# A change to a kernel

A Trainium2 kernel in raw Bass. Each change is traced through the code before it is run; then its result is given, and at the end why.

## The inputs

From the reference program:

~~~python
kernel_name = 'mk_gps_d1_gnn_r8_8e0326'
~~~

The reference program's inputs, by name, type and shape:

~~~text
x: float32 [384, 1024]
src: int32 [6528]
dst: int32 [6528]
edge_type_5: int32 [6528]
L0_gnn_edge_type_weights: float32 [4]
L0_gnn_wq: float32 [1024, 1024]
L0_gnn_bq: float32 [1024]
L0_gnn_wk: float32 [1024, 1024]
L0_gnn_bk: float32 [1024]
L0_gnn_wv: float32 [1024, 1024]
L0_gnn_bv: float32 [1024]
L0_gnn_wiq: float32 [1024, 1024]
L0_gnn_biq: float32 [1024]
L0_gnn_wik: float32 [1024, 1024]
L0_gnn_bik: float32 [1024]
L0_gnn_wiv: float32 [1024, 1024]
L0_gnn_biv: float32 [1024]
L0_gnn_wo: float32 [1024, 1024]
L0_gnn_bo: float32 [1024]
L0_mix_Wqkv: float32 [1024, 3072]
L0_mix_W1: float32 [64, 64]
L0_mix_b1: float32 [64]
L0_mix_W2: float32 [64, 1]
L0_mix_b2: float32 [1]
L0_mix_Wout: float32 [1024, 1024]
L0_mix_bout: float32 [1024]
L0_ffn_q_node_w: float32 [15, 1024]
L0_ffn_q_node_b: float32 [15]
L0_ffn_q_w1: float32 [16, 1024, 64]
L0_ffn_q_b1: float32 [16, 64]
L0_ffn_q_w2: float32 [16, 64, 1024]
L0_ffn_q_b2: float32 [16, 1024]
L0_ffn_k_node_w: float32 [15, 1024]
L0_ffn_k_node_b: float32 [15]
L0_ffn_k_w1: float32 [16, 1024, 64]
L0_ffn_k_b1: float32 [16, 64]
L0_ffn_k_w2: float32 [16, 64, 1024]
L0_ffn_k_b2: float32 [16, 1024]
L0_ffn_v_node_w: float32 [15, 1024]
L0_ffn_v_node_b: float32 [15]
L0_ffn_v_w1: float32 [16, 1024, 64]
L0_ffn_v_b1: float32 [16, 64]
L0_ffn_v_w2: float32 [16, 64, 1024]
L0_ffn_v_b2: float32 [16, 1024]
~~~

## The kernel

This version passes the check below. Parts that the changes do not touch are left out, as marked.

~~~python
from contextlib import ExitStack
import concourse.bass as bass
from concourse import mybir
F32 = mybir.dt.float32
F32R = mybir.dt.float32r
BF16 = mybir.dt.bfloat16
I32 = mybir.dt.int32
ALU = mybir.AluOpType
ACT = mybir.ActivationFunctionType
AX_X = mybir.AxisListType.X
P = 128
N = 384
D = 1024
NT = N // P
KT = D // P
MB = 256
GROUPS = D // MB
DH = 64
HG = MB // DH
E = 6528
ET = E // P
LEAVES = 16
EPS = 1e-5
BIG = 1e30
# ... lines 25 to 31 stand in the diff
U_OUT = U_MIX + 3 * GROUPS
U_FFN = U_OUT + 2 * GROUPS
UNITS = U_FFN + 6 * GROUPS
LN_FILLS = KT
PRE = LN_FILLS
class Index:
    def __init__(self, base, it=None, step=0):
        self.base, self.it, self.step = base, it, step
    def __add__(self, k):
        return Index(self.base + k, self.it, self.step)
    def value(self, times=1, plus=0):
        fixed = self.base * times + plus
        return fixed if self.it is None else self.it * (self.step * times) + fixed
# ... lines 45 to 52 left out
        self.eng, self.sem, self.n, self.it, self.per = eng, sem, 0, None, 0
    def begin(self, it, per):
        self.base, self.it, self.per = self.n, it, per
    def end(self, turns):
        assert self.n - self.base == self.per, (self.n - self.base, self.per)
        self.n, self.it = self.base + self.per * turns, None
    def done(self, ins):
        self.n += 1
        ins.then_inc(self.sem, 1)
        self.eng.wait_ge(self.sem, self.n if self.it is None else self.it * self.per + self.n)
def fill_of(n):
    late = n.base >= U_FFN
    return Index(2 * n.base + PRE + (LN_FILLS if late else 0), n.it, 2 * n.step)
def t_gnn(g, h, t):
    return Index(12 * g.base + 3 * h + t, g.it, 12 * g.step)
T_MIX0 = 12 * GROUPS
def t_mix(g, k):
    return Index(T_MIX0 + 14 * g.base + k, g.it, 14 * g.step)
T_FFN0 = T_MIX0 + 14 * GROUPS
def pv_gnn(g, h):
    return Index(4 * g.base + h, g.it, 4 * g.step)
PV_MIX0 = 4 * GROUPS
def pv_mix(g, k):
    return Index(PV_MIX0 + 6 * g.base + k, g.it, 6 * g.step)
PV_NODE = PV_MIX0 + 6 * GROUPS
PV_SEL = PV_NODE + 1
def s_of(kind, g, h, t):
    return Index((0 if kind == "gnn" else 12 * GROUPS) + 12 * g.base + 3 * h + t, g.it, 12 * g.step)
# ... lines 81 to 83 left out
def program(nc, x, wstream, ecols, pp_in, consts, w1m, w2m, bo, bout, nodes, b2, out):
    with ExitStack() as ctx:
        def sb(name, shape, dt):
            return ctx.enter_context(nc.sbuf_tensor(name, shape, dt))
        def region(name, kib, *layouts):
            made = []
            for layout in layouts:
                with ExitStack() as s:
                    made.append([s.enter_context(nc.sbuf_tensor(n, sh, dt)) for n, sh, dt in layout])
            sb(name, [P, int(kib * 256)], F32)
            return made
        def sem(name):
            return ctx.enter_context(nc.semaphore(name))
        ident = sb("ident", [P, P], F32)
        pp = sb("pp", [P, PP], F32)
# ... lines 99 to 116 stand in the diff
                "region_heads", 18,
                [("onehot", [P, 2, 4, 2, N], BF16), ("iota_row", [P, N], F32), ("escale", [P, ET], F32),
# ... lines 119 to 121 left out
                [("q_hi", [P, 2, N], F32R), ("q_lo", [P, 2, N], F32R), ("k_hi", [P, 2, N], F32R),
                 ("k_lo", [P, 2, N], F32R), ("v_hi", [P, NT, MB], F32R), ("v_lo", [P, NT, MB], F32R)],
                [("h_lo", act3, F32R), ("b2_hi0", [LEAVES, MB], F32R), ("b2_lo0", [LEAVES, MB], F32R),
# ... lines 125 to 132 stand in the diff
            [("p_ring", [P, PR, N], F32), ("pT_hi", [P, NT, N], F32R), ("pT_lo", [P, NT, N], F32R)],
            [("x1", [P, NT, D], F32), ("b2_raw", [LEAVES, 3, D], F32)])
        (mask8,), (w1_raw, w1_hi, w1_lo, hid, w2bd, row_e), (neg_leaf, nsel, h_tmp, dec, lev1, lev2, lev3, sel) = region(
            "region_mask", 6.5, [("mask8", [P, NT, N], F32)],
            [("w1_raw", [P, P], F32), ("w1_hi", [P, P], F32R), ("w1_lo", [P, P], F32R), ("hid", [P, 2, N], F32),
             ("w2bd", [P, 2, HG], F32), ("row_e", [HG, N], F32)],
            [("neg_leaf", [P, D], BF16), ("nsel", [P, N], BF16), ("h_tmp", [P, N], F32),
             ("dec", [P, NT, 3, LEAVES], F32), ("lev1", [P, NT * 3, 2], F32), ("lev2", [P, NT * 3, 4], F32),
             ("lev3", [P, NT * 3, 8], F32), ("sel", [P, NT * 3, LEAVES], F32)])
        small = sb("small", [P, 160], F32)
        nbias, esum, rsum = small[:, 0:PR], small[:, PR:2 * PR], small[:, 2 * PR:3 * PR]
        alpha, nalpha = small[:, 18:30], small[:, 30:42]
        rowneg, rowsum, rowinv = (small[:, c:c + 1] for c in range(42, 45))
# ... lines 146 to 152 stand in the diff
        g_bank = [bank(f"g_bank{i}") for i in range(2)]
        s_bank = [bank(f"s_bank{i}") for i in range(3)]
        t_bank = [bank(f"t_bank{i}") for i in range(2)]
        o_bank = bank("o_bank")
        x_in, small_in, late_in = sem("x_in"), sem("small_in"), sem("late_in")
        w1_in, x1_in, bias_in = sem("w1_in"), sem("x1_in"), sem("bias_in")
# ... lines 159 to 161 left out
        g_full = sem("g_full")
        g_hi = sem("g_hi")
        g_free = sem("g_free")
        s_full = sem("s_full")
# ... lines 166 to 168 left out
        t_full, t_hi = sem("t_full"), sem("t_hi")
        t_free = sem("t_free")
        o_full = sem("o_full")
        o_free = sem("o_free")
# ... lines 173 to 177 left out
        ln_v, ln_a = sem("ln_v"), sem("ln_a")
        hid_ready = sem("hid_ready")
        row_v, row_a_sem = sem("row_v"), sem("row_a_sem")
        w1_ready = sem("w1_ready")
        split_done = sem("split_done")
# ... lines 183 to 187 left out
        out_ready, out_done = sem("out_ready"), sem("out_done")
        dve_step, act_step, pool_step = sem("dve_step"), sem("act_step"), sem("pool_step")
# ... lines 190 to 195 stand in the diff
                sp.dma_start(raw[:, s, :], wstream[s]).then_inc(raw_in[s], 16)
            with sp.Fori(1, UNITS // 2) as i:
# ... lines 198 to 201 left out
            for t in range(NT):
                sp.wait_ge(out_ready, 2 * (t + 1))
                sp.dma_start(out[t * P:(t + 1) * P, :], out_sb[:, t, :]).then_inc(out_done, 16)
# ... lines 205 to 267 left out
        def _(act):
# ... lines 269 to 275 left out
            def split_hi(n):
                s = n.slot(2)
                act.wait_ge(raw_in[s], n.turn(2).value(16, 16))
                if not (n.it is None and n.base < 2):
                    act.wait_ge(g_full, fill_of(n + -1).value())
                nc.scalar.activation(flat(w_hi[s][:, :, :]), raw[:, s, :], ACT.Copy).then_inc(w_hi_ready, 1)
            def take_T(n, hi, tile, bias, func=ACT.Identity, tiles=(0, 1)):
                for m in tiles:
                    f = fill_of(n) + m
                    act.wait_ge(g_full, f.value(1, 1))
# ... lines 286 to 291 left out
                    ins.then_inc(g_hi, 1)
            def take_N(n, half, hi, cols):
                act.wait_ge(g_full, (fill_of(n) + half).value(1, 1))
                t0, nt = (0, 2) if half == 0 else (2, 1)
                nc.scalar.activation(hi[:, t0:t0 + nt, cols],
                                     g_bank[half][:, 0:nt * MB].rearrange("p (t m) -> p t m", m=MB),
                                     ACT.Copy).then_inc(g_hi, 1)
# ... lines 299 to 305 stand in the diff
            def exps(kind, g, h):
                for t in range(NT):
# ... lines 308 to 311 left out
                    if kind == "gnn":
                        ins = nc.scalar.activation(tile, tile, ACT.Exp, bias=nbias[:, s:s + 1], scale=-1.0,
                                                   accum_out=esum[:, s:s + 1])
# ... lines 315 to 319 left out
            def take_pT(tile_of):
                for t in range(NT):
                    f = tile_of(t)
                    act.wait_ge(t_full, f.value(1, 1))
                    nc.scalar.activation(pT_hi[:, :, t * P:(t + 1) * P],
                                         t_bank[f.slot(2)][:, 0:N].rearrange("p (m n) -> p m n", n=P),
                                         ACT.Copy).then_inc(t_hi, 1)
            def take_o(dst, g, h, o):
                act.wait_ge(o_full, o.value(1, 1))
                r = DH * (h % 2)
                nc.scalar.activation(dst[r:r + DH, bass.ds(g.value(2, h // 2), 1), :].rearrange("p a n -> p (a n)"),
                                     o_bank[r:r + DH, 0:N], ACT.Copy).then_inc(o_free, 1)
            act.wait_ge(soft_v, 1)
            nc.scalar.activation(wtmp, wtmp, ACT.Exp, scale=-1.0).then_inc(soft_a, 1)
# ... lines 334 to 338 left out
            with act.Fori(0, 6) as it:
                for s in range(2):
# ... lines 341 to 402 stand in the diff
            take_norm(fill_of(Index(U_FFN)).value() - LN_FILLS)
# ... lines 404 to 406 left out
            def second_bias(f, n, cols):
                s = n.slot(2)
                nc.scalar.activation(b2_hi[s][:, :], b2_raw[:, f, cols], ACT.Copy).then_inc(b2_hi_ready, 1)
            act.wait_ge(x1_in, 64)
            for f in range(3):
                act.wait_ge(o_full, PV_SEL + f + 1)
                nc.scalar.activation(selT[:, :], o_bank[0:LEAVES, 0:N], ACT.Copy).then_inc(selT_ready, 1)
# ... lines 414 to 431 left out
            for t in range(NT):
                q = S_FFN0 + t
                act.wait_ge(e_in, q + 1)
                nc.scalar.activation(pf_ring[:, t, :], s_bank[q % 3][:, 0:N], ACT.Exp, bias=nbias[:, t:t + 1],
                                     scale=FFN_SCALE, accum_out=esum[:, t:t + 1]).then_inc(e_done, 1)
            for t in range(NT):
                act.wait_ge(t_full, T_FFN0 + t + 1)
                nc.scalar.activation(pTf_hi[:, :, t * P:(t + 1) * P],
                                     t_bank[t % 2][:, 0:N].rearrange("p (m n) -> p m n", n=P),
                                     ACT.Copy).then_inc(t_hi, 1)
        @block.vector
        def _(dve):
# ... lines 444 to 450 stand in the diff
             .then_inc(key_ready, 1)
            etw = pp[:, C_ETW:C_ETW + 4]
            V.scalar_tensor_tensor(wtmp, etw, -1.0, etw, ALU.mult, ALU.max).then_inc(soft_v, 1)
            dve.wait_ge(soft_a, 1)
            V.tensor_scalar(wtmp, wtmp, 1.0, None, ALU.add).then_inc(soft_v, 1)
# ... lines 456 to 477 left out
            def split_lo(n):
                s = n.slot(2)
                dve.wait_ge(w_hi_ready, n.value(1, 1))
                V.tensor_tensor(flat(w_lo[s][:, :, :]), raw[:, s, :], flat(w_hi[s][:, :, :]), ALU.subtract) \
                 .then_inc(w_lo_ready, 1)
# ... lines 483 to 485 left out
            def take_T(n, hi, lo, tile, bias, tiles=(0, 1)):
                for m in tiles:
# ... lines 488 to 490 left out
                    at = bass.ds(tile.value(1, m), 1)
# ... lines 492 to 497 left out
                    ins.then_inc(g_free, 1)
            def take_N(n, half, hi, lo, cols):
                g_hi_wait(fill_of(n) + half)
                t0, nt = (0, 2) if half == 0 else (2, 1)
# ... lines 502 to 513 stand in the diff
                dve.wait_ge(ln_a, n + 1)
                own.done(V.tensor_tensor(ntmp, rstd, rstd, ALU.mult))
# ... lines 516 to 518 left out
                for t in range(NT):
                    last = V.tensor_scalar(nat[:, t, :], src[:, t, :], mv[:, t, 0:1], rstd[:, t:t + 1],
                                           ALU.subtract, ALU.mult)
                last.then_inc(ln_v, 1)
# ... lines 523 to 529 stand in the diff
                own.done(V.reciprocal(rsum[:, slot:slot + 1], esum[:, slot:slot + 1]))
                V.tensor_scalar(ring[:, slot, :], ring[:, slot, :], rsum[:, slot:slot + 1], None, ALU.mult) \
                 .then_inc(p_ready, 1)
            def scores(kind, g, h):
                waiting = []
                for t in range(NT):
                    q = s_of(kind, g, h, t)
                    s = q.slot(PR)
                    dve.wait_ge(s_full, q.value(1, 1))
                    src = s_bank[q.slot(3)][:, 0:N]
# ... lines 540 to 553 left out
            def take_pT(tile_of):
                for t in range(NT):
                    f = tile_of(t)
                    dve.wait_ge(t_hi, f.value(1, 1))
                    cols = slice(t * P, (t + 1) * P)
                    V.tensor_tensor(pT_lo[:, :, cols], t_bank[f.slot(2)][:, 0:N].rearrange("p (m n) -> p m n", n=P),
                                    pT_hi[:, :, cols], ALU.subtract).then_inc(t_free, 1)
# ... lines 561 to 573 left out
            with dve.Fori(0, 6) as it:
                for s in range(2):
                    n = Index(U_QKV + s, it, 2)
                    split_lo(n + 1)
# ... lines 578 to 584 stand in the diff
            dve.wait_ge(mask_full, 1)
# ... lines 586 to 593 left out
            for k in range(1, 4):
                own.done(V.tensor_scalar(term, code, float(k), w8[:, k:k + 1], ALU.is_equal, ALU.mult))
                own.done(V.tensor_tensor(acc, acc, term, ALU.add))
# ... lines 597 to 663 stand in the diff
                    t0, nt = (0, 2) if half == 0 else (2, 1)
# ... lines 665 to 680 stand in the diff
             .then_inc(node_ready, 1)
            take_norm(fill_of(Index(U_FFN)).value() - LN_FILLS)
            dve.wait_ge(o_full, PV_NODE + 1)
# ... lines 684 to 686 left out
            last.then_inc(o_free, 1)
            dve.wait_ge(o_free, 1 + PV_NODE + 1)
# ... lines 689 to 761 left out
        def _(pe):
            mm = nc.tensor.matmul
            def product(out, pairs):
                todo = [(a[i], b[j]) for a, b in pairs for i, j in ((0, 0), (0, 1), (1, 0))]
                for c, (a, b) in enumerate(todo):
                    last = mm(out, a, b, start=c == 0, stop=c == len(todo) - 1)
                return last
            def unit_ready(n):
                pe.wait_ge(w_lo_ready, n.value(1, 1))
            def taken(f):
                pe.wait_ge(g_free, f.value(1, 2))
            def gemm_T(n, src_hi, src_lo, k0=0, tiles=(0, 1), before=None, after=None):
                s = n.slot(2)
                for m in tiles:
# ... lines 776 to 778 left out
                    pe.wait_ge(g_free, f.value(1, 1))
                    out, c = g_bank[m][:, 0:N], slice(m * P, (m + 1) * P)
                    if before:
# ... lines 782 to 788 stand in the diff
                    if after:
                        last = after(m, out)
                    last.then_inc(g_full, 1)
            def gemm_N(n, src_hi, src_lo, k0, half, after=None):
# ... lines 793 to 795 left out
                pe.wait_ge(g_free, (fill_of(n) + half).value(1, 1))
# ... lines 797 to 816 left out
            def head_scores(kind, g, h):
                r = slice(DH * (h % 2), DH * (h % 2) + DH)
                m = h // 2
                for t in range(NT):
                    q = s_of(kind, g, h, t)
                    pe.wait_ge(e_done, q.value(1, 1))
                    c = slice(t * P, (t + 1) * P)
                    product(s_bank[q.slot(3)][:, 0:N],
                            [((q_hi[r, m, c], q_lo[r, m, c]), (k_hi[r, m, :], k_lo[r, m, :]))]).then_inc(s_full, 1)
# ... lines 826 to 834 left out
            def head_out(h, last_tile, o):
                pe.wait_ge(t_free, last_tile.value(1, 3))
                pe.wait_ge(o_free, o.value(1, 1))
                c = slice((h // 2) * P, (h // 2 + 1) * P)
                product(o_bank[:, 0:N], [((v_hi[:, m, c], v_lo[:, m, c]), (pT_hi[:, m, :], pT_lo[:, m, :]))
                                         for m in range(NT)]).then_inc(o_full, 1)
# ... lines 841 to 857 left out
            for t in range(NT):
                mm(s_bank[t][:, 0:N], zeros[:, 0:P], zeros[:, :], start=True, stop=False, skip_group_check=True)
# ... lines 860 to 866 stand in the diff
                    last.then_inc(oh_free, 1)
            pe.wait_ge(oh_ready, 13)
# ... lines 869 to 938 stand in the diff
            pe.wait_ge(o_free, PV_NODE + 1)
# ... lines 940 to 946 stand in the diff
            for f in range(3):
                pe.wait_ge(o_free, PV_SEL + f + 1)
                for t in range(NT):
                    last = nc.tensor.transpose(o_bank[0:LEAVES, t * P:(t + 1) * P], sel[:, 3 * t + f, :], ident[:, :])
                last.then_inc(o_full, 1)
                pe.wait_ge(o_free, PV_SEL + f + 2)
                with pe.Fori(0, 2) as it:
                    for s in range(2):
                        n = Index(U_FFN + 8 * f + s, it, 2)
# ... lines 956 to 962 stand in the diff
                    for s in range(2):
# ... lines 964 to 1008 left out
def kernel(**inputs):
# ... lines 1010 to 1012 left out
    def arr(name):
        return np.asarray(inputs[name])
# ... lines 1015 to 1020 left out
    gnn = {k: arr("L0_gnn_" + k) for k in ("wq", "wk", "wv", "wiq", "wik", "wiv", "wo")}
# ... lines 1022 to 1033 left out
    def wide(v):
        return np.broadcast_to(v.reshape(1, -1), (P, v.size))
    node_b = np.zeros((3, LEAVES), np.float32)
# ... lines 1037 to 1039 left out
        nodes[i, :LEAVES - 1] = arr(f"L0_ffn_{f}_node_w")
    pp = np.concatenate(
# ... lines 1042 to 1048 stand in the diff
                             wide((2.0 ** (4.0 * (np.arange(ET) - 25))).astype(np.float32))], axis=1)
    arrays = {
# ... lines 1051 to 1071 left out
~~~

## The check

Each version is built for the chip and then run in the instruction-level simulator with its race detector on. The run must end, and the outputs must be finite and agree with the reference within bounds. A version can fail by a data race, a semaphore race, a deadlock, NaN or inf, wrong values, a read of memory that it has not written, or a refusal by the build. The simulator fills memory that was never written with NaN and refuses most reads of bytes that still belong to an earlier tile.

## Change 1, to the kernel above

~~~diff
--- before.py
+++ after.py
@@ -25,7 +25,8 @@
 ATT_SCALE = DH ** -0.5
 FFN_SCALE = D ** -0.5
 C_BQKV, C_BIQ, C_BIK, C_BIV, C_B1, C_MB1, C_MB2, C_ETW, C_NB = 0, 24, 32, 40, 48, 72, 73, 74, 78
-PP = C_NB + 48
+C_ZERO = C_NB + 48
+PP = C_ZERO + 2
 U_QKV = 0
 U_GNN = U_QKV + 3 * GROUPS
 U_MIX = U_GNN + 3 * GROUPS
@@ -99,18 +100,20 @@
         raw = sb("raw", [P, 2, KT * MB], F32)
         w_hi = [sb(f"w_hi{s}", [P, KT, MB], F32R) for s in range(2)]
         w_lo = [sb(f"w_lo{s}", [P, KT, MB], F32R) for s in range(2)]
-        xT_hi = sb("xT_hi", [P, KT, N], F32R)
-        xT_lo = sb("xT_lo", [P, KT, N], F32R)
         act3 = [P, KT, N]
-        (qkv_hi, qkv_lo), (oT_hi, oT_lo, o_mix, bo_b, bout_b, node_raw, node_hi, node_lo), \
-            (qf_hi, qf_lo, kf_hi, kf_lo, vf_hi, vf_lo) = region(
-                "region_qkv", 72.5,
-                [("qkv_hi", [P, 3 * KT, N], F32R), ("qkv_lo", [P, 3 * KT, N], F32R)],
-                [("oT_hi", [P, 2 * KT, N], F32R), ("oT_lo", [P, 2 * KT, N], F32R), ("o_mix", act3, F32),
+        T_X, T_Q, T_K, T_V = 0, KT, 2 * KT, 3 * KT
+        pad = [P, KT * N]
+        (act_hi, act_lo), (_, oT_hi, o_mix, _, oT_lo, bo_b, bout_b, node_raw, node_hi, node_lo), \
+            (_, qf_hi, kf_hi, vf_hi, _, qf_lo, kf_lo, vf_lo) = region(
+                "region_act", 96.5,
+                [("act_hi", [P, 4 * KT, N], F32R), ("act_lo", [P, 4 * KT, N], F32R)],
+                [("x_hi_place1", pad, F32), ("oT_hi", [P, 2 * KT, N], F32R), ("o_mix", act3, F32),
+                 ("x_lo_place1", pad, F32), ("oT_lo", [P, 2 * KT, N], F32R),
                  ("bo_b", [P, D], F32), ("bout_b", [P, D], F32), ("node_raw", [P, KT, 48], F32),
                  ("node_hi", [P, KT, 48], F32R), ("node_lo", [P, KT, 48], F32R)],
-                [("qf_hi", act3, F32R), ("qf_lo", act3, F32R), ("kf_hi", act3, F32R), ("kf_lo", act3, F32R),
-                 ("vf_hi", [P, NT, D], F32R), ("vf_lo", [P, NT, D], F32R)])
+                [("x_hi_place2", pad, F32), ("qf_hi", act3, F32R), ("kf_hi", act3, F32R), ("vf_hi", [P, NT, D], F32R),
+                 ("x_lo_place2", pad, F32), ("qf_lo", act3, F32R), ("kf_lo", act3, F32R),
+                 ("vf_lo", [P, NT, D], F32R)])
         (onehot, iota_row, escale, ecol_i, ecol, ekey, edup, eval_, tri, junk, zeros), \
             (q_hi, q_lo, k_hi, k_lo, v_hi, v_lo), (h_lo, b2_hi0, b2_lo0, b2_hi1, b2_lo1, selT), \
             (pf_ring, pTf_hi, pTf_lo) = region(
@@ -125,8 +128,9 @@
                  ("b2_hi1", [LEAVES, MB], F32R), ("b2_lo1", [LEAVES, MB], F32R), ("selT", [LEAVES, N], F32R)],
                 [("pf_ring", [P, NT, N], F32), ("pTf_hi", [P, NT, N], F32R), ("pTf_lo", [P, NT, N], F32R)])
         b2_hi, b2_lo = [b2_hi0, b2_hi1], [b2_lo0, b2_lo1]
-        (nat,), (o_gnn,), (h_hi,), (out_sb,) = region(
-            "region_nat", 12, [("nat", [P, NT, D], F32)], [("o_gnn", act3, F32)], [("h_hi", act3, F32R)],
+        (nat,), (o_gnn,), (y_acc,), (h_hi,), (out_sb,) = region(
+            "region_nat", 12, [("nat", [P, NT, D], F32)], [("o_gnn", act3, F32)], [("y_acc", [P, NT, D], F32)],
+            [("h_hi", act3, F32R)],
             [("out_sb", [P, NT, D], F32)])
         (x_sb,), (p_ring, pT_hi, pT_lo), (x1, b2_raw) = region(
             "region_x", 24, [("x_sb", [P, NT, D], F32)],
@@ -146,7 +150,7 @@
         w8, wtmp, wtmp2 = small[:, 48:52], small[:, 52:56], small[:, 56:60]
         mv = small[:, 60:66].rearrange("p (t c) -> p t c", c=2)
         ve, rec, rstd, ntmp = (small[:, 66 + 3 * i:69 + 3 * i] for i in range(4))
-        stats = small[:, 80:116].rearrange("p (t c) -> p t c", t=NT)
+        stats = small[:, 80:152].rearrange("p (t c) -> p t c", t=NT)
         etmp = sb("etmp", [P, ET], F32)
         def bank(name):
             return ctx.enter_context(nc.psum_tensor(name, [P, 512], F32))
@@ -190,6 +194,8 @@
         block = ctx.enter_context(nc.Block())
         def flat(a):
             return a.rearrange("p a b -> p (a b)")
+        def next_bias(col, s, it):
+            return Index(col + 2, it, 4) if s == 0 else Index(col + 4, it, C_ZERO - (col + 4))
         @block.sync
         def _(sp):
             for s in range(2):
@@ -299,7 +305,7 @@
             def take_norm(fill0):
                 for k in range(KT):
                     act.wait_ge(g_full, fill0 + k + 1)
-                    nc.scalar.activation(xT_hi[:, k, :], g_bank[k % 2][:, 0:N], ACT.Copy).then_inc(g_hi, 1)
+                    nc.scalar.activation(act_hi[:, k, :], g_bank[k % 2][:, 0:N], ACT.Copy).then_inc(g_hi, 1)
             def root(n):
                 act.wait_ge(ln_v, 2 * n + 1)
                 nc.scalar.activation(rstd, rec, ACT.Sqrt).then_inc(ln_a, 1)
@@ -341,62 +347,80 @@
                     n = Index(U_QKV + s, it, 2)
                     split_hi(n + 1)
                     tile = Index(2 * s, it, 4)
-                    take_T(n, qkv_hi, tile, tile + C_BQKV)
+                    take_T(n, act_hi, tile + T_Q, tile + C_BQKV)
+            zero = Index(0)
+            split_hi(Index(U_GNN + 1))
+            take_T(Index(U_GNN), k_hi, zero, Index(C_BIK))
+            split_hi(Index(U_GNN + 2))
+            take_T(Index(U_GNN + 1), q_hi, zero, Index(C_BIQ))
+            def rest_of_group(kind, g, n, t_of, o_of, dst, bias_k, bias_q, with_next=True):
+                take_pT(lambda t: t_of(0, t))
+                take_o(dst, g, 0, o_of(0))
+                exps(kind, g, 2)
+                take_pT(lambda t: t_of(1, t))
+                take_o(dst, g, 1, o_of(1))
+                if with_next:
+                    act.wait_ge(s_full, s_of(kind, g, 3, 2).value(1, 1))
+                    take_T(n + 3, k_hi, zero, bias_k)
+                exps(kind, g, 3)
+                take_pT(lambda t: t_of(2, t))
+                if with_next:
+                    take_T(n + 4, q_hi, zero, bias_q, tiles=(0,))
+                take_o(dst, g, 2, o_of(2))
+                split_hi(n + 5)
+                take_pT(lambda t: t_of(3, t))
             with act.Fori(0, 2) as it:
                 for s in range(2):
                     g = Index(s, it, 2)
                     n = Index(U_GNN + 3 * s, it, 6)
-                    zero = Index(0)
-                    split_hi(n + 1)
-                    take_T(n, k_hi, zero, Index(C_BIK + 2 * s, it, 4))
-                    split_hi(n + 2)
-                    take_T(n + 1, q_hi, zero, Index(C_BIQ + 2 * s, it, 4))
+                    bias_k, bias_q = next_bias(C_BIK, s, it), next_bias(C_BIQ, s, it)
                     exps("gnn", g, 0)
-                    take_N(n + 2, 0, v_hi, slice(0, MB))
                     split_hi(n + 3)
+                    for half in range(2):
+                        take_N(n + 2, half, v_hi, slice(0, MB))
                     exps("gnn", g, 1)
-                    take_N(n + 2, 1, v_hi, slice(0, MB))
-                    for h in range(HG):
-                        take_pT(lambda t: t_gnn(g, h, t))
-                        if h < 2:
-                            exps("gnn", g, h + 2)
-                        take_o(o_gnn, g, h, pv_gnn(g, h))
+                    split_hi(n + 4)
+                    rest_of_group("gnn", g, n, lambda h, t: t_gnn(g, h, t), lambda h: pv_gnn(g, h), o_gnn,
+                                  bias_k, bias_q)
+                    take_T(n + 4, q_hi, zero, bias_q, tiles=(1,))
+                    take_o(o_gnn, g, 3, pv_gnn(g, 3))
             act.wait_ge(w1_in, 96)
             nc.scalar.activation(w1_hi[:, :], w1_raw[:, :], ACT.Copy).then_inc(w1_ready, 1)
-            with act.Fori(0, 2) as it:
+            def hidden(g, m):
+                act.wait_ge(o_full, pv_mix(g, m).value(1, 1))
+                nc.scalar.activation(hid[:, m, :], o_bank[:, 0:N], ACT.Relu,
+                                     bias=pp[:, C_MB1:C_MB1 + 1]).then_inc(o_free, 1)
+            for m in range(2):
+                hidden(Index(0), m)
+            for gi in range(GROUPS):
+                g = Index(gi)
+                n = Index(U_MIX + 3 * gi)
+                more = gi < GROUPS - 1
+                act.wait_ge(row_v, g.value(3, 1))
+                nc.scalar.activation(row_e[:, :], row_e[:, :], ACT.Exp, scale=-1.0).then_inc(t_hi, 1)
+                act.wait_ge(row_v, g.value(3, 2))
+                nc.scalar.activation(row_e[:, :], row_e[:, :], ACT.Exp, bias=rowneg[0:HG, :],
+                                     accum_out=rowsum[0:HG, :]).then_inc(row_a_sem, 1)
+                split_hi(n + 3)
+                take_N(n + 2, 0, v_hi, slice(0, MB))
+                act.wait_ge(t_full, t_mix(g, 1).value(1, 1))
+                nc.scalar.activation(alpha, t_bank[1][:, 0:NT * HG], ACT.Copy).then_inc(t_hi, 1)
+                act.wait_ge(t_hi, t_mix(g, 1).value(1, 1))
+                exps("mix", g, 0)
+                take_N(n + 2, 1, v_hi, slice(0, MB))
+                exps("mix", g, 1)
+                split_hi(n + 4)
+                rest_of_group("mix", g, n, lambda h, t: t_mix(g, 2 + 3 * h + t), lambda h: pv_mix(g, 2 + h), o_mix,
+                              None, None, more)
+                if more:
+                    hidden(g + 1, 0)
+                    take_T(n + 4, q_hi, zero, None, tiles=(1,))
+                take_o(o_mix, g, 3, pv_mix(g, 5))
+                if more:
+                    hidden(g + 1, 1)
+            with act.Fori(0, 3) as it:
                 for s in range(2):
-                    g = Index(s, it, 2)
-                    n = Index(U_MIX + 3 * s, it, 6)
-                    zero = Index(0)
-                    split_hi(n + 1)
-                    take_T(n, k_hi, zero, None)
-                    split_hi(n + 2)
-                    for m in range(2):
-                        take_T(n + 1, q_hi, zero, None, tiles=(m,))
-                        act.wait_ge(o_full, pv_mix(g, m).value(1, 1))
-                        nc.scalar.activation(hid[:, m, :], o_bank[:, 0:N], ACT.Relu,
-                                             bias=pp[:, C_MB1:C_MB1 + 1]).then_inc(o_free, 1)
-                    act.wait_ge(row_v, g.value(3, 1))
-                    nc.scalar.activation(row_e[:, :], row_e[:, :], ACT.Exp, scale=-1.0).then_inc(t_hi, 1)
-                    act.wait_ge(row_v, g.value(3, 2))
-                    nc.scalar.activation(row_e[:, :], row_e[:, :], ACT.Exp, bias=rowneg[0:HG, :],
-                                         accum_out=rowsum[0:HG, :]).then_inc(row_a_sem, 1)
-                    take_N(n + 2, 0, v_hi, slice(0, MB))
-                    act.wait_ge(t_full, t_mix(g, 1).value(1, 1))
-                    nc.scalar.activation(alpha, t_bank[1][:, 0:NT * HG], ACT.Copy).then_inc(t_hi, 1)
-                    act.wait_ge(t_hi, t_mix(g, 1).value(1, 1))
-                    split_hi(n + 3)
-                    exps("mix", g, 0)
-                    take_N(n + 2, 1, v_hi, slice(0, MB))
-                    exps("mix", g, 1)
-                    for h in range(HG):
-                        take_pT(lambda t: t_mix(g, 2 + 3 * h + t))
-                        if h < 2:
-                            exps("mix", g, h + 2)
-                        take_o(o_mix, g, h, pv_mix(g, 2 + h))
-            with act.Fori(0, GROUPS) as it:
-                for s in range(2):
-                    split_hi(Index(U_OUT + s + 1, it, 2))
+                    split_hi(Index(U_OUT + s + 3, it, 2))
             root(1)
             act.wait_ge(bias_in, 48)
             nc.scalar.activation(flat(node_hi[:, :, :]), flat(node_raw[:, :, :]), ACT.Copy).then_inc(node_hi_ready, 1)
@@ -444,7 +468,7 @@
             own = Steps(dve, dve_step)
             V = nc.vector
             for c, (s, k) in enumerate(((g_free, 2), (e_done, 3), (t_free, 2), (o_free, 1), (oh_free, 2))):
-                V.memset(small[:, 150 + c:151 + c], 0.0).then_inc(s, k)
+                V.memset(small[:, 153 + c:154 + c], 0.0).then_inc(s, k)
             dve.wait_ge(small_in, 64)
             own.done(V.tensor_copy(flat(ecol[:, :, :]), flat(ecol_i[:, :, :])))
             V.scalar_tensor_tensor(ekey[:, :], ecol[:, 0, :], float(N), ecol[:, 1, :], ALU.mult, ALU.add) \
@@ -502,12 +526,14 @@
                 V.tensor_tensor(lo[:, t0:t0 + nt, cols], g_bank[half][:, 0:nt * MB].rearrange("p (t m) -> p t m", m=MB),
                                 hi[:, t0:t0 + nt, cols], ALU.subtract).then_inc(g_free, 1)
             def norm(src, n):
+                chunks = 2 if n == 0 else GROUPS
+                if n == 0:
+                    for t in range(NT):
+                        for c in range(2):
+                            last = V.bn_stats(stats[:, t, 6 * c:6 * c + 6], src[:, t, c * 512:(c + 1) * 512])
+                    own.done(last)
                 for t in range(NT):
-                    for c in range(2):
-                        last = V.bn_stats(stats[:, t, 6 * c:6 * c + 6], src[:, t, c * 512:(c + 1) * 512])
-                own.done(last)
-                for t in range(NT):
-                    last = V.bn_aggr(mv[:, t, :], stats[:, t, :])
+                    last = V.bn_aggr(mv[:, t, :], stats[:, t, 0:6 * chunks])
                 own.done(last)
                 own.done(V.tensor_scalar(ve, mv[:, :, 1], EPS, None, ALU.add))
                 V.reciprocal(rec, ve).then_inc(ln_v, 1)
@@ -523,7 +549,7 @@
             def take_norm(fill0):
                 for k in range(KT):
                     g_hi_wait(Index(fill0 + k))
-                    V.tensor_tensor(xT_lo[:, k, :], g_bank[k % 2][:, 0:N], xT_hi[:, k, :], ALU.subtract) \
+                    V.tensor_tensor(act_lo[:, k, :], g_bank[k % 2][:, 0:N], act_hi[:, k, :], ALU.subtract) \
                      .then_inc(g_free, 1)
             def normalise(ring, q, slot):
                 dve.wait_ge(e_done, q.value(1, 4))
@@ -578,7 +604,7 @@
                     dve.wait_ge(oh_free, it * 2 + (s + 1))
                     edge_tiles(s, Index(4 * s, it, 8), 4)
                     tile = Index(2 * s, it, 4)
-                    take_T(n, qkv_hi, qkv_lo, tile, tile + C_BQKV)
+                    take_T(n, act_hi, act_lo, tile + T_Q, tile + C_BQKV)
             dve.wait_ge(oh_free, 13)
             edge_tiles(0, Index(48), ET - 48)
             split_lo(Index(U_GNN + 1))
@@ -597,67 +623,84 @@
             for t in range(NT):
                 last = V.copy_predicated(mask8[:, t, :], s_bank[t][:, 0:N].bitcast(I32), acc[:, t, :])
             last.then_inc(mask_ready, 1)
+            zero = Index(0)
+            take_T(Index(U_GNN), k_hi, k_lo, zero, Index(C_BIK))
+            split_lo(Index(U_GNN + 2))
+            take_T(Index(U_GNN + 1), q_hi, q_lo, zero, Index(C_BIQ))
+            def rest_of_group(kind, g, n, t_of, bias_k, bias_q, with_next=True):
+                take_pT(lambda t: t_of(0, t))
+                split_lo(n + 4)
+                if not with_next:
+                    keep_N(n + 3)
+                scores(kind, g, 2)
+                take_pT(lambda t: t_of(1, t))
+                if with_next:
+                    take_T(n + 3, k_hi, k_lo, zero, bias_k)
+                scores(kind, g, 3)
+                take_pT(lambda t: t_of(2, t))
+                if with_next:
+                    take_T(n + 4, q_hi, q_lo, zero, bias_q, tiles=(0,))
+                split_lo(n + 5)
+                take_pT(lambda t: t_of(3, t))
+            def keep_N(n):
+                cols = slice((n.base - U_OUT) * MB, (n.base - U_OUT + 1) * MB)
+                for half in range(2):
+                    dve.wait_ge(g_full, (fill_of(n) + half).value(1, 1))
+                    t0, nt = (0, 2) if half == 0 else (2, 1)
+                    V.tensor_copy(y_acc[:, t0:t0 + nt, cols],
+                                  g_bank[half][:, 0:nt * MB].rearrange("p (t m) -> p t m", m=MB)).then_inc(g_free, 1)
             with dve.Fori(0, 2) as it:
                 own.begin(it, 2 * 12)
                 for s in range(2):
                     g = Index(s, it, 2)
                     n = Index(U_GNN + 3 * s, it, 6)
-                    zero = Index(0)
-                    take_T(n, k_hi, k_lo, zero, Index(C_BIK + 2 * s, it, 4))
-                    split_lo(n + 2)
-                    take_T(n + 1, q_hi, q_lo, zero, Index(C_BIQ + 2 * s, it, 4))
+                    bias_k, bias_q = next_bias(C_BIK, s, it), next_bias(C_BIQ, s, it)
                     scores("gnn", g, 0)
-                    take_N(n + 2, 0, v_hi, v_lo, slice(0, MB))
                     split_lo(n + 3)
+                    for half in range(2):
+                        take_N(n + 2, half, v_hi, v_lo, slice(0, MB))
                     scores("gnn", g, 1)
-                    take_N(n + 2, 1, v_hi, v_lo, slice(0, MB))
-                    for h in range(HG):
-                        take_pT(lambda t: t_gnn(g, h, t))
-                        if h < 2:
-                            scores("gnn", g, h + 2)
-                    split_lo(n + 4)
+                    rest_of_group("gnn", g, n, lambda h, t: t_gnn(g, h, t), bias_k, bias_q)
+                    take_T(n + 4, q_hi, q_lo, zero, bias_q, tiles=(1,))
                 own.end(2)
             dve.wait_ge(w1_ready, 1)
             V.tensor_tensor(w1_lo[:, :], w1_raw[:, :], w1_hi[:, :], ALU.subtract).then_inc(w1_ready, 1)
-            with dve.Fori(0, 2) as it:
-                own.begin(it, 2 * (24 + 2))
-                for s in range(2):
-                    g = Index(s, it, 2)
-                    n = Index(U_MIX + 3 * s, it, 6)
-                    zero = Index(0)
-                    take_T(n, k_hi, k_lo, zero, None)
-                    split_lo(n + 2)
-                    take_T(n + 1, q_hi, q_lo, zero, None)
-                    dve.wait_ge(t_full, t_mix(g, 0).value(1, 1))
-                    V.tensor_scalar(row_e[:, :], t_bank[0][0:HG, 0:N], pp[0:HG, C_MB2:C_MB2 + 1], -80.0,
-                                    ALU.add, ALU.max).then_inc(row_v, 1)
-                    dve.wait_ge(t_hi, t_mix(g, 0).value(1, 1))
-                    V.tensor_scalar(row_e[:, :], row_e[:, :], 1.0, None, ALU.add).then_inc(t_free, 1)
-                    dve.wait_ge(t_free, t_mix(g, 0).value(1, 3))
-                    own.done(V.reciprocal(row_e[:, :], row_e[:, :]))
-                    V.reduce_max(rowneg[0:HG, :], row_e[:, :], AX_X, negate=True).then_inc(row_v, 1)
-                    dve.wait_ge(row_a_sem, g.value(1, 1))
-                    own.done(V.reciprocal(rowinv[0:HG, :], rowsum[0:HG, :]))
-                    V.tensor_scalar(row_e[:, :], row_e[:, :], rowinv[0:HG, :], ATT_SCALE, ALU.mult, ALU.mult) \
-                     .then_inc(row_v, 1)
-                    take_N(n + 2, 0, v_hi, v_lo, slice(0, MB))
-                    dve.wait_ge(t_hi, t_mix(g, 1).value(1, 1))
-                    V.tensor_scalar(nalpha, t_bank[1][:, 0:NT * HG], -1.0, None, ALU.mult).then_inc(t_free, 1)
-                    dve.wait_ge(t_free, t_mix(g, 1).value(1, 3))
-                    split_lo(n + 3)
-                    scores("mix", g, 0)
-                    take_N(n + 2, 1, v_hi, v_lo, slice(0, MB))
-                    scores("mix", g, 1)
-                    for h in range(HG):
-                        take_pT(lambda t: t_mix(g, 2 + 3 * h + t))
-                        if h < 2:
-                            scores("mix", g, h + 2)
-                    split_lo(n + 4)
-                own.end(2)
-            dve.wait_ge(x1_in, 64)
+            for gi in range(GROUPS):
+                g = Index(gi)
+                n = Index(U_MIX + 3 * gi)
+                more = gi < GROUPS - 1
+                dve.wait_ge(t_full, t_mix(g, 0).value(1, 1))
+                V.tensor_scalar(row_e[:, :], t_bank[0][0:HG, 0:N], pp[0:HG, C_MB2:C_MB2 + 1], -80.0,
+                                ALU.add, ALU.max).then_inc(row_v, 1)
+                dve.wait_ge(t_hi, t_mix(g, 0).value(1, 1))
+                V.tensor_scalar(row_e[:, :], row_e[:, :], 1.0, None, ALU.add).then_inc(t_free, 1)
+                dve.wait_ge(t_free, t_mix(g, 0).value(1, 3))
+                own.done(V.reciprocal(row_e[:, :], row_e[:, :]))
+                V.reduce_max(rowneg[0:HG, :], row_e[:, :], AX_X, negate=True).then_inc(row_v, 1)
+                dve.wait_ge(row_a_sem, g.value(1, 1))
+                own.done(V.reciprocal(rowinv[0:HG, :], rowsum[0:HG, :]))
+                V.tensor_scalar(row_e[:, :], row_e[:, :], rowinv[0:HG, :], ATT_SCALE, ALU.mult, ALU.mult) \
+                 .then_inc(row_v, 1)
+                split_lo(n + 3)
+                take_N(n + 2, 0, v_hi, v_lo, slice(0, MB))
+                dve.wait_ge(t_hi, t_mix(g, 1).value(1, 1))
+                V.tensor_scalar(nalpha, t_bank[1][:, 0:NT * HG], -1.0, None, ALU.mult).then_inc(t_free, 1)
+                dve.wait_ge(t_free, t_mix(g, 1).value(1, 3))
+                scores("mix", g, 0)
+                take_N(n + 2, 1, v_hi, v_lo, slice(0, MB))
+                scores("mix", g, 1)
+                rest_of_group("mix", g, n, lambda h, t: t_mix(g, 2 + 3 * h + t), None, None, more)
+                if more:
+                    take_T(n + 4, q_hi, q_lo, zero, None, tiles=(1,))
+            for u in range(1, GROUPS):
+                keep_N(Index(U_OUT + u))
+                split_lo(Index(U_OUT + u + 2))
             dve.wait_ge(bias_in, 48)
             own.done(V.tensor_tensor(bo_b[:, :], bo_b[:, :], bout_b[:, :], ALU.add))
+            dve.wait_ge(x1_in, 64)
+            dve.wait_ge(g_free, fill_of(Index(U_OUT + GROUPS)).value(1, 2))
             own.done(V.tensor_tensor(x1[:, :, :], x1[:, :, :], bo_b[:, None, :].to_broadcast([P, NT, D]), ALU.add))
+            own.done(V.tensor_tensor(x1[:, :, :], x1[:, :, :], y_acc[:, :, :], ALU.add))
             def add_N(n, cols):
                 for half in range(2):
                     dve.wait_ge(g_full, (fill_of(n) + half).value(1, 1))
@@ -665,16 +708,18 @@
                     V.tensor_tensor(x1[:, t0:t0 + nt, cols], x1[:, t0:t0 + nt, cols],
                                     g_bank[half][:, 0:nt * MB].rearrange("p (t m) -> p t m", m=MB),
                                     ALU.add).then_inc(g_free, 1)
-            with dve.Fori(0, 2) as it:
-                for s in range(2):
-                    n = Index(U_OUT + s, it, 2)
-                    add_N(n, bass.ds(Index(s * MB, it, 2 * MB).value(), MB))
+            for u in range(GROUPS):
+                n = Index(U_OUT + GROUPS + u)
+                cols = slice(u * MB, (u + 1) * MB)
+                add_N(n, cols)
+                if u < GROUPS - 1:
                     split_lo(n + 2)
-            for u in range(GROUPS):
-                add_N(Index(U_OUT + GROUPS + u), slice(u * MB, (u + 1) * MB))
-                if u < GROUPS - 1:
-                    split_lo(Index(U_OUT + GROUPS + u + 2))
-            dve.wait_ge(g_free, fill_of(Index(U_FFN)).value() - LN_FILLS + 2)
+                dve.wait_ge(g_free, fill_of(n + 1).value(1, 2))
+                if u == GROUPS - 1:
+                    dve.wait_ge(ln_v, 2)
+                for t in range(NT):
+                    last = V.bn_stats(stats[:, t, 6 * u:6 * u + 6], x1[:, t, cols])
+            own.done(last)
             norm(x1, 1)
             dve.wait_ge(node_hi_ready, 1)
             V.tensor_tensor(flat(node_lo[:, :, :]), flat(node_raw[:, :, :]), flat(node_hi[:, :, :]), ALU.subtract) \
@@ -782,7 +827,9 @@
                         before(m, out)
                     for k in range(KT):
                         w2 = (w_hi[s][:, k, c], w_lo[s][:, k, c])
-                        x2 = (src_hi[:, k0 + k, :], src_lo[:, k0 + k, :])
+                        at = k0 + k if isinstance(k0, int) else bass.ds(k0.value(1, k), 1)
+                        x2 = [a[:, at, :] if isinstance(k0, int) else a[:, at, :].rearrange("p a n -> p (a n)")
+                              for a in (src_hi, src_lo)]
                         for a, b in ((0, 0), (0, 1), (1, 0)):
                             last = mm(out, w2[a], x2[b], start=not before and k == 0 and a + b == 0,
                                       stop=not after and k == KT - 1 and a == 1)
@@ -860,7 +907,7 @@
             taken(fill_of(Index(0)))
             with pe.Fori(0, 6) as it:
                 for s in range(2):
-                    gemm_T(Index(U_QKV + s, it, 2), xT_hi, xT_lo)
+                    gemm_T(Index(U_QKV + s, it, 2), act_hi, act_lo)
                     pe.wait_ge(oh_ready, it * 2 + (s + 1))
                     for j in range(4):
                         last = mask_tile(s, j)
@@ -869,70 +916,91 @@
             for j in range(ET - 48):
                 last = mask_tile(0, j, j == ET - 49)
             last.then_inc(mask_full, 1)
+            def rest_of_group(kind, g, t_of, o_of, fill_tile, hidden_layer=None):
+                def T(h):
+                    head_T(kind, g, h, lambda t: t_of(h, t))
+                def out(h):
+                    head_out(h, t_of(h, 2), o_of(h))
+                T(0)
+                fill_tile(0)
+                out(0)
+                head_scores(kind, g, 2)
+                T(1)
+                fill_tile(1)
+                out(1)
+                head_scores(kind, g, 3)
+                T(2)
+                fill_tile(2)
+                out(2)
+                T(3)
+                if hidden_layer:
+                    hidden_layer(0)
+                fill_tile(3)
+                out(3)
+                if hidden_layer:
+                    hidden_layer(1)
+            taken(fill_of(Index(U_QKV + 2 * GROUPS)))
+            gemm_T(Index(U_GNN), act_hi, act_lo, T_K)
+            gemm_T(Index(U_GNN + 1), act_hi, act_lo, T_Q)
             with pe.Fori(0, 2) as it:
                 for s in range(2):
                     g = Index(s, it, 2)
                     n = Index(U_GNN + 3 * s, it, 6)
-                    if s == 0:
-                        taken(fill_of(Index(U_QKV + 2 * GROUPS)))
-                    gemm_T(n, qkv_hi, qkv_lo, KT)
-                    gemm_T(n + 1, qkv_hi, qkv_lo, 0)
+                    def next_tile(i):
+                        src = (T_K, T_Q)[i // 2]
+                        gemm_T(n + (3 + i // 2), act_hi, act_lo, src if s == 0 else Index(src, it, T_X - src),
+                               tiles=(i % 2,))
                     taken(fill_of(n + 2))
                     pe.wait_ge(mask_ready, 2)
                     head_scores("gnn", g, 0)
-                    gemm_N(n + 2, qkv_hi, qkv_lo, 2 * KT, 0)
+                    for half in range(2):
+                        gemm_N(n + 2, act_hi, act_lo, T_V, half)
                     head_scores("gnn", g, 1)
-                    gemm_N(n + 2, qkv_hi, qkv_lo, 2 * KT, 1)
-                    for h in range(HG):
-                        head_T("gnn", g, h, lambda t: t_gnn(g, h, t))
-                        if h < 2:
-                            head_scores("gnn", g, h + 2)
-                        if h == 0:
-                            taken(fill_of(n + 3))
-                        head_out(h, t_gnn(g, h, 2), pv_gnn(g, h))
+                    rest_of_group("gnn", g, lambda h, t: t_gnn(g, h, t), lambda h: pv_gnn(g, h), next_tile)
+            def hidden_layer(g, m):
+                pe.wait_ge(o_free, pv_mix(g, m).value(1, 1))
+                product(o_bank[:, 0:N], [((w1_hi[:, :], w1_lo[:, :]), (k_hi[:, m, :], k_lo[:, m, :]))]) \
+                    .then_inc(o_full, 1)
             pe.wait_ge(w1_ready, 2)
+            for m in range(2):
+                hidden_layer(Index(0), m)
+            for gi in range(GROUPS):
+                g = Index(gi)
+                n = Index(U_MIX + 3 * gi)
+                more = gi < GROUPS - 1
+                taken(fill_of(n + 2))
+                head_scores("mix", g, 0)
+                pe.wait_ge(o_free, pv_mix(g, 1).value(1, 2))
+                pe.wait_ge(t_free, t_mix(g, 0).value(1, 1))
+                for m in range(2):
+                    last = mm(t_bank[0][0:HG, 0:N], w2bd[:, m, :], hid[:, m, :], start=m == 0, stop=m == 1)
+                last.then_inc(t_full, 1)
+                gemm_N(n + 2, act_hi, act_lo, T_X, 0)
+                pe.wait_ge(row_v, g.value(3, 3))
+                pe.wait_ge(t_free, t_mix(g, 1).value(1, 1))
+                for t in range(NT):
+                    last = mm(t_bank[1][:, t * HG:(t + 1) * HG], row_e[:, t * P:(t + 1) * P], ident[0:HG, 0:HG],
+                              start=True, stop=True)
+                last.then_inc(t_full, 1)
+                gemm_N(n + 2, act_hi, act_lo, T_X, 1)
+                head_scores("mix", g, 1)
+                def next_tile(i):
+                    if more:
+                        gemm_T(n + (3 + i // 2), act_hi, act_lo, T_X, tiles=(i % 2,))
+                    else:
+                        if i == 0:
+                            pe.wait_ge(split_done, 1)
+                        gemm_N(n + (3 + i // 2), oT_hi, oT_lo, 0, i % 2)
+                rest_of_group("mix", g, lambda h, t: t_mix(g, 2 + 3 * h + t), lambda h: pv_mix(g, 2 + h), next_tile,
+                              (lambda m: (taken(fill_of(n + 4)), hidden_layer(g + 1, m))) if more else None)
+            for u in (2, 3):
+                for half in range(2):
+                    gemm_N(Index(U_OUT + u), oT_hi, oT_lo, 0, half)
+            pe.wait_ge(split_done, 1 + GROUPS)
             with pe.Fori(0, 2) as it:
                 for s in range(2):
-                    g = Index(s, it, 2)
-                    n = Index(U_MIX + 3 * s, it, 6)
-                    gemm_T(n, xT_hi, xT_lo)
-                    for m in range(2):
-                        gemm_T(n + 1, xT_hi, xT_lo, tiles=(m,))
-                        if m == 0:
-                            taken(fill_of(n + 1))
-                        pe.wait_ge(o_free, pv_mix(g, m).value(1, 1))
-                        product(o_bank[:, 0:N], [((w1_hi[:, :], w1_lo[:, :]), (k_hi[:, m, :], k_lo[:, m, :]))]) \
-                            .then_inc(o_full, 1)
-                    taken(fill_of(n + 2))
-                    head_scores("mix", g, 0)
-                    pe.wait_ge(o_free, pv_mix(g, 1).value(1, 2))
-                    pe.wait_ge(t_free, t_mix(g, 0).value(1, 1))
-                    for m in range(2):
-                        last = mm(t_bank[0][0:HG, 0:N], w2bd[:, m, :], hid[:, m, :], start=m == 0, stop=m == 1)
-                    last.then_inc(t_full, 1)
-                    gemm_N(n + 2, xT_hi, xT_lo, 0, 0)
-                    pe.wait_ge(row_v, g.value(3, 3))
-                    pe.wait_ge(t_free, t_mix(g, 1).value(1, 1))
-                    for t in range(NT):
-                        last = mm(t_bank[1][:, t * HG:(t + 1) * HG], row_e[:, t * P:(t + 1) * P], ident[0:HG, 0:HG],
-                                  start=True, stop=True)
-                    last.then_inc(t_full, 1)
-                    gemm_N(n + 2, xT_hi, xT_lo, 0, 1)
-                    head_scores("mix", g, 1)
-                    for h in range(HG):
-                        head_T("mix", g, h, lambda t: t_mix(g, 2 + 3 * h + t))
-                        if h < 2:
-                            head_scores("mix", g, h + 2)
-                        if h == 0:
-                            taken(fill_of(n + 3))
-                        head_out(h, t_mix(g, 4 + 3 * h), pv_mix(g, 2 + h))
-            for b in range(2):
-                pe.wait_ge(split_done, (1, 1 + GROUPS)[b])
-                with pe.Fori(0, 2) as it:
-                    for s in range(2):
-                        n = Index(U_OUT + 4 * b + s, it, 2)
-                        for half in range(2):
-                            gemm_N(n, oT_hi, oT_lo, b * KT, half)
+                    for half in range(2):
+                        gemm_N(Index(U_OUT + GROUPS + s, it, 2), oT_hi, oT_lo, KT, half)
             norm_T(1, fill_of(Index(U_FFN)).value() - LN_FILLS)
             taken(fill_of(Index(U_FFN)))
             pe.wait_ge(node_ready, 1)
@@ -940,7 +1008,7 @@
             for t in range(NT):
                 c = slice(t * P, (t + 1) * P)
                 last = product(o_bank[:, t * 48:(t + 1) * 48],
-                               [((xT_hi[:, k, c], xT_lo[:, k, c]), (node_hi[:, k, :], node_lo[:, k, :]))
+                               [((act_hi[:, k, c], act_lo[:, k, c]), (node_hi[:, k, :], node_lo[:, k, :]))
                                 for k in range(KT)])
             last.then_inc(o_full, 1)
             pe.wait_ge(sel_ready, 1)
@@ -956,7 +1024,7 @@
                         def leaf_mask(m, out):
                             cols = bass.ds(Index(s * MB + m * P, it, 2 * MB).value(), P)
                             mm(out, neg_leaf[:, cols], nsel[:, :], start=True, stop=False)
-                        gemm_T(n, xT_hi, xT_lo, before=leaf_mask)
+                        gemm_T(n, act_hi, act_lo, before=leaf_mask)
                 first = Index(U_FFN + 8 * f + 4)
                 taken(fill_of(first))
                 with pe.Fori(0, 2) as it:
@@ -1042,7 +1110,8 @@
         [rows(arr("L0_gnn_" + b)) for b in ("bq", "bk", "bv", "biq", "bik", "biv")]
         + [rows(arr(f"L0_ffn_{f}_b1").reshape(-1)) for f in "qkv"]
         + [np.concatenate([arr("L0_mix_b1")] * 2).reshape(P, 1), wide(arr("L0_mix_b2")),
-           wide(arr("L0_gnn_edge_type_weights")), wide(node_b)], axis=1)
+           wide(arr("L0_gnn_edge_type_weights")), wide(node_b),
+           np.zeros((P, 2), np.float32)], axis=1)
     assert pp.shape == (P, PP)
     ecols = np.stack([arr(n).reshape(ET, P).T for n in ("src", "dst", "edge_type_5")], axis=1)
     consts = np.concatenate([wide(np.arange(N, dtype=np.float32)),
~~~

### Trace

1. Hunks in order.
 - `C_ZERO` adds two columns to `pp`.
 - `xT_*` and `qkv_*` merge into `act_hi`/`act_lo` in `region_act`.
 - `y_acc` joins `region_nat`.
 - `stats` grows to columns 80:152, and the seed memsets move to 153 and up.
 - `next_bias` is added, and `take_norm` writes `act_*`.
 - ACT is reordered: k and q tile 0 of the next group are taken inside `rest_of_group`, and the mix loop is unrolled.
 - DVE follows the same plan. `keep_N` copies the first four `U_OUT` units into `y_acc`, and `bn_stats` runs per 256-column chunk.
 - PE interleaves next-group GEMM tiles as `fill_tile(0..3)`. For the last mix group these become `gemm_N` of `U_OUT` and `U_OUT+1`.
 - The host appends two zero columns.

2. Space in `region_act`. `act_hi` and `act_lo` take 2 x 32 x 384 x 4 = 98304 bytes. Layout two is 12288 + 24576 + 12288 + 12288 + 24576 + 8192 + 4608 = 98816, exactly 96.5 KiB. Layout three is 98304. The old `xT` pair (24 KiB) plus 72.5 KiB was the same total, so there is no growth here. `y_acc` is 12288 bytes, which is the region's 12 KiB.

3. Overlays. `x_hi_place1` covers `T_X`, `oT_hi` covers hi Q and K, and `o_mix` covers hi V. `bo_b` begins at 86016, the start of lo V. In the old layout it began 24576 bytes into `qkv_lo`, also lo V. Does the last GNN group still read Q or K while `oT_hi` is written? With s=1 and it=1, `Index(src, it, T_X - src)` gives src + T_X - src = 0, so that group reads only `T_X`. With s=1 and it=0 it reads `src`. The overlay holds as far as the printed lines go; the engine code that writes `oT_*` is left out.

4. `small`. 3 x 24 = 72 columns fill 80:152, and the memsets use columns 153 to 157 of 160. They are disjoint.

5. `next_bias`. For s=0 it gives col+2 and col+6 (groups 1 and 3). For s=1 it gives col+4, then `C_ZERO`. The step is C_ZERO - (col + 4), so it=1 lands on the two zero columns. Correct.

6. Weight splits. ACT does U_GNN+1 and +2 ahead of the loop, then n+3, n+4 and n+5 per group. Group 3 of mix ends at U_OUT+2, and the tail loop runs U_OUT+3 to U_OUT+8 = U_FFN. On DVE the last group likewise reaches U_OUT+2, the `keep_N` loop adds +3 to +5, and the add loop adds +6 to +8. The sequences match, and none is skipped or repeated.

7. Overwrite of `k_hi` in a normal group. ACT waits `s_full` of head 3, tile 2, before `take_T(n + 3, k_hi, ...)`. PE issues `head_scores(kind, g, 3)` after `fill_tile(1)`, whose bank does not depend on that take. DVE takes the same fills after `take_pT(lambda t: t_of(1, t))`, while PE makes them at `fill_tile(0)` and `fill_tile(1)`, the latter after `T(1)`. The order agrees on all three engines.

8. Last mix group (gi=3, `more` False). PE issues `T(0)`, `fill_tile(0)` = `gemm_N(U_OUT, half 0)`, `out(0)`, `head_scores 2`, `T(1)`, then `fill_tile(1)` = `gemm_N(U_OUT, half 1)`. DVE issues `take_pT` for head 0, `split_lo(n + 4)`, `keep_N(n + 3)`, `scores 2`, then `take_pT` for head 1. Can `keep_N(n + 3)` finish at that point? It loops over both halves: `dve.wait_ge(g_full, (fill_of(n) + half).value(1, 1))`. Half 0 is met by `fill_tile(0)`. Half 1 needs the `g_full` increment of `fill_tile(1)`. Only PE fills increment it, so PE must first get through `T(1)`.

9. Can PE get through `T(1)` without DVE? Mix tiles for head h have numbers 2+3h+t, so head 1 owns tiles 5, 6 and 7. `take_pT` reads `t_bank[f.slot(2)]`, so they use banks 1, 0 and 1. Tile 7 needs the bank holding tile 5. Its last reader is DVE's `V.tensor_tensor(pT_lo..., t_bank[f.slot(2)]...)`, which increments `t_free`. `t_free` is seeded with 2 and gets one increment per tile. A wait of f+1, the form printed for `t_mix` tiles 0 and 1, means tile 7 needs relative value 8: two seeds and six releases, tiles 0 to 5. Tile 5 is released only in DVE's head-1 `take_pT`, which stands after `keep_N` on that queue. DVE has by then released tiles 0 to 4 (value 7).

10. Closing the circle. DVE waits for half 1 of U_OUT; that waits for PE to pass `T(1)`; tile 7 waits for DVE's release of tile 5; that release is behind the DVE wait. The body of `head_T` is left out, but two banks carry three tiles, so a safe `head_T` has to wait there. ACT cannot help: its head-1 `take_pT` increments `t_hi`, not `t_free`. The Trainium skill describes the VectorE queue as strict FIFO, so `take_pT` cannot slip past the blocked `keep_N`. Groups 0 to 2 avoid this, since inside `rest_of_group` `keep_N` runs only under `if not with_next`.

11. Could half 1 be issued earlier? `next_tile(i)` picks half `i % 2` of unit `n + (3 + i // 2)`, so i=1 is half 1 of U_OUT, called only after `T(1)`. No other call makes that fill; the later `for u in (2, 3)` handles other units.

12. Remaining places. `y_acc` overlays `o_gnn`; its first write follows `g_full` of a GEMM behind `split_done`, so the reader of `o_gnn` is done if that count marks its end (its code is left out). `nat` is written after the `y_acc` read, which ends in `own.done`. `bn_stats` per chunk waits `g_free` of the add before it.

13. Weighing. The arithmetic, overlays and earlier groups trace clean. The cycle in the fourth mix group does not depend on timing: every schedule reaches it. The forecast is a hang there, with DVE blocked in `keep_N` and PE blocked on the third transpose of head 1. The remaining doubt is the unseen body of `head_T`.

Verdict before the run: it deadlocks (chance of passing: 5 in 100).

### Result

The version deadlocked.

~~~text
DeadlockException: Deadlock detected!
simulate(): machine quiescent with 57 timeline(s) still parked — deadlock:
  core 0 I-2612: parked on SemWait { wait: SyncWait { sync_type: semaphore, id: 112, ant_name: Some("g_hi"), wait_mode: sem_ge_imm, wait_value: Some(66), wait_reg: None }, receive_overhead_ns: 7 }
  core 0 I-5460: parked on SemWait { wait: SyncWait { sync_type: semaphore, id: 122, ant_name: Some("o_free"), wait_mode: sem_ge_imm, wait_value: Some(23), wait_reg: None }, receive_overhead_ns: 29 }
[cut]
~~~

## Trying a fix

In the cut message, `o_free` 23 is `pv_mix(g, 0)` of mix group 1: 16 + 6 = 22, plus 1. One seed makes it require outputs 0 to 21 released. Output 21 is group 0's head 3, which `out(3)` issues only after the blocked `hidden_layer(0)`: PE waits on itself. ACT stands in `hidden(g + 1, 0)`, so DVE's `g_hi` 66, likely fill 65, unit 28's q tile 1, never comes. Both hidden calls must follow head 3; renumbering could break left-out `o_free` waiters. Two further waits on later work sit behind: `keep_N(n + 3)` before head 1's `take_pT` (steps 8 to 10), and, at `u == 3`, `fill_of(n + 1)`, which adds `LN_FILLS` and asks 106 where only 98 can be reached before the norm.

~~~diff
--- before.py
+++ after.py
@@ -414,8 +414,8 @@
                               None, None, more)
                 if more:
-                    hidden(g + 1, 0)
                     take_T(n + 4, q_hi, zero, None, tiles=(1,))
                 take_o(o_mix, g, 3, pv_mix(g, 5))
                 if more:
+                    hidden(g + 1, 0)
                     hidden(g + 1, 1)
             with act.Fori(0, 3) as it:
@@ -631,10 +631,10 @@
                 take_pT(lambda t: t_of(0, t))
                 split_lo(n + 4)
-                if not with_next:
-                    keep_N(n + 3)
                 scores(kind, g, 2)
                 take_pT(lambda t: t_of(1, t))
                 if with_next:
                     take_T(n + 3, k_hi, k_lo, zero, bias_k)
+                else:
+                    keep_N(n + 3)
                 scores(kind, g, 3)
                 take_pT(lambda t: t_of(2, t))
@@ -715,5 +715,5 @@
                 if u < GROUPS - 1:
                     split_lo(n + 2)
-                dve.wait_ge(g_free, fill_of(n + 1).value(1, 2))
+                dve.wait_ge(g_free, fill_of(n).value(1, 4))
                 if u == GROUPS - 1:
                     dve.wait_ge(ln_v, 2)
@@ -934,9 +934,8 @@
                 out(2)
                 T(3)
-                if hidden_layer:
-                    hidden_layer(0)
                 fill_tile(3)
                 out(3)
                 if hidden_layer:
+                    hidden_layer(0)
                     hidden_layer(1)
             taken(fill_of(Index(U_QKV + 2 * GROUPS)))
~~~

PE and ACT now both handle head 3 as output 21 and the hidden tiles as 22 and 23. `keep_N` follows head 1's transposes, where both fills can arrive, and still frees the banks before `fill_tile(2)` needs them. `fill_of(n).value(1, 4)` gives 98 at `u == 3` and the old value elsewhere. No buffer grows. The remaining risk lies in left-out waits and overlays of the fourth mix group and beyond, which the first run never reached. Chance of passing: 72 in 100.

The patched version passed the check.

The pass confirms the three edits together; none was tested alone, nor was the patched version run on a chip. The patch cures the cycle by restoring the order in which outputs are numbered. It gives up a part of the change: `hidden_layer(0)` no longer runs between `T(3)` and `fill_tile(3)`. The `keep_N` edit rests on the left-out `head_T`; the `g_free` edit follows from printed arithmetic.

## Why change 1 failed

A count on `o_free` names an output only while PE produces outputs in the order of their numbers; otherwise an in-order queue can wait for its own later work. The counters and program order give this rule. Before the change, each group's hidden layers stood at its start, behind the previous group's last `head_out`, in every queue that handles them. A chip would hang too (not run), since the Trainium skill names unsatisfiable semaphore waits as a cause of hangs.

The trace in hindsight. The forecast of a deadlock was right. Its cause was not the reported one: steps 8 to 10 place the hang in mix group 3, while the run stopped in group 0.

Step 13, "earlier groups trace clean", is false, and so is "every schedule reaches it": none gets past group 0.

Step 12, "`bn_stats` per chunk waits `g_free` of the add before it", fails at `u == 3`: there `n + 1` has base `U_FFN`, and the `LN_FILLS` that `fill_of` adds come from `take_norm`, later on DVE. The patched version waits on the add's own fills.

Step 3, "that group reads only `T_X`", says too much: `next_tile` reads `T_X` there, but the same group's `gemm_N(n + 2, act_hi, act_lo, T_V, half)` reads V. The answer to the step's question, that the group reads no Q or K, holds.

The `keep_N` cycle of steps 8 to 10 rests on the left-out `head_T`, and no run reached it. In the patched version `keep_N(n + 3)` stands behind head 1's `take_pT`, so that cycle is gone.

To carry over. When a change pulls the next group's work ahead on an in-order queue, compute the number each moved or new wait needs and check that enough releases to reach it can come without work that stands later on that queue, directly or through another engine. Here the missing release was ACT's `take_o`, which needed PE's later `out(3)`. Do this from the first group on, and recheck index helpers such as `fill_of` where they cross an offset.
